# A change to a kernel

A Trainium2 kernel in Tile for eight cores. Each change is traced through the code before it is run; then its result is given, and at the end why.

## The inputs

From the reference program:

~~~python
kernel_name = 'mk_conv_seq_d2_conv_nchw512_da11cf'
def setup_float32(seed: int = 0):
    np.random.seed(seed)
    _w = jnp.asarray
    def _rec_inputs():
        import jax
        import jax.numpy as jnp
        _gk = jax.random.key(0)
        x = -0.0002928 + 1 * jax.random.normal(jax.random.fold_in(_gk, 1), (8, 512, 32, 32), jnp.float32)
        return x
    x = _rec_inputs()
    def _L0_conv_setup():
        import jax, jax.numpy as jnp
        import numpy as np
        import math
        C = 512
        NUM_HEADS = 8
        HEAD_DIM = C // NUM_HEADS
        GROUPS = 8
        EPS = 1e-05
        key = jax.random.key(0)
        ks = jax.random.split(key, 7)
        B, H, W = (8, 32, 32)
        x = jax.random.normal(ks[0], (B, C, H, W), dtype=jnp.float32)
        gn_scale = jax.random.normal(ks[1], (C,), dtype=jnp.float32) * 0.02 + 1.0
        gn_bias = jax.random.normal(ks[2], (C,), dtype=jnp.float32) * 0.02
        qkv_w = jax.random.normal(ks[3], (3 * C, C), dtype=jnp.float32) / math.sqrt(C)
        qkv_b = jax.random.normal(ks[4], (3 * C,), dtype=jnp.float32) * 0.02
        proj_w = jax.random.normal(ks[5], (C, C), dtype=jnp.float32) / math.sqrt(C)
        proj_b = jax.random.normal(ks[6], (C,), dtype=jnp.float32) * 0.02
        return {'x': x, 'gn_scale': gn_scale, 'gn_bias': gn_bias, 'qkv_w': qkv_w, 'qkv_b': qkv_b, 'proj_w': proj_w, 'proj_b': proj_b}
    _L0_conv_all = _L0_conv_setup()
    _L0_conv_in = {k: v for k, v in _L0_conv_all.items() if k in ('gn_scale', 'gn_bias', 'qkv_w', 'qkv_b', 'proj_w', 'proj_b', )}
    del _L0_conv_all
    def _L1_conv_setup():
        import jax, jax.numpy as jnp
        import numpy as np
        NUM_HEADS = 8
        NUM_GROUPS = 32
        EPS = 1e-05
        key = jax.random.key(0)
        ks = jax.random.split(key, 7)
        B, C, H, W = (8, 512, 32, 32)
        x = jax.random.normal(ks[0], (B, C, H, W), dtype=jnp.float32)
        gn_w = jnp.ones((C,), dtype=jnp.float32)
        gn_b = jnp.zeros((C,), dtype=jnp.float32)
        qkv_w = jax.random.normal(ks[1], (3 * C, C), dtype=jnp.float32) * (1.0 / np.sqrt(C))
        qkv_b = jnp.zeros((3 * C,), dtype=jnp.float32)
        proj_w = jax.random.normal(ks[2], (C, C), dtype=jnp.float32) * (1.0 / np.sqrt(C))
        proj_b = jnp.zeros((C,), dtype=jnp.float32)
        return {'x': x, 'gn_w': gn_w, 'gn_b': gn_b, 'qkv_w': qkv_w, 'qkv_b': qkv_b, 'proj_w': proj_w, 'proj_b': proj_b}
    _L1_conv_all = _L1_conv_setup()
    _L1_conv_in = {k: v for k, v in _L1_conv_all.items() if k in ('gn_w', 'gn_b', 'qkv_w', 'qkv_b', 'proj_w', 'proj_b', )}
    del _L1_conv_all
    return {
        "x": x,
        "L0_conv_gn_scale": _L0_conv_in["gn_scale"],
        "L0_conv_gn_bias": _L0_conv_in["gn_bias"],
        "L0_conv_qkv_w": _L0_conv_in["qkv_w"],
        "L0_conv_qkv_b": _L0_conv_in["qkv_b"],
        "L0_conv_proj_w": _L0_conv_in["proj_w"],
        "L0_conv_proj_b": _L0_conv_in["proj_b"],
        "L1_conv_gn_w": _L1_conv_in["gn_w"],
        "L1_conv_gn_b": _L1_conv_in["gn_b"],
        "L1_conv_qkv_w": _L1_conv_in["qkv_w"],
        "L1_conv_qkv_b": _L1_conv_in["qkv_b"],
        "L1_conv_proj_w": _L1_conv_in["proj_w"],
        "L1_conv_proj_b": _L1_conv_in["proj_b"],
    }
def setup_inputs():
    return {k: jnp.asarray(v).astype(jnp.bfloat16) for k, v in setup_float32(0).items()}
~~~

## The kernel

This version passes the check below.

~~~python
from concourse import bass, mybir
from concourse.libnrt import get_dma_mask_from_physical, logical_to_physical_core_id
from concourse.masks import make_identity
F32 = mybir.dt.float32
BF = mybir.dt.bfloat16
ACT = mybir.ActivationFunctionType
ALU = mybir.AluOpType
ET = mybir.EngineType
GROUPS8 = [list(range(8))]
def input_shard_spec():
    return {"x": (("core_a", "core_b", "hbm"), None, None, None)}
def kernel(tc, ins, outs):
    nc = tc.nc
    out = outs[0]
    lay = [
        dict(g=ins["L0_conv_gn_scale"], b=ins["L0_conv_gn_bias"], qw=ins["L0_conv_qkv_w"], qb=ins["L0_conv_qkv_b"],
             pw=ins["L0_conv_proj_w"], pb=ins["L0_conv_proj_b"], gs=64),
        dict(g=ins["L1_conv_gn_w"], b=ins["L1_conv_gn_b"], qw=ins["L1_conv_qkv_w"], qb=ins["L1_conv_qkv_b"],
             pw=ins["L1_conv_proj_w"], pb=ins["L1_conv_proj_b"], gs=16),
    ]
    x_in = ins["x"].rearrange("b (t p) h w -> (b t) p (h w)", p=128)
    ov = out.rearrange("b (t p) h w -> p b t (h w)", p=128)
    with (
        tc.sbuf_pool(name="const", bufs=1) as cp,
        tc.sbuf_pool(name="work", bufs=2) as wp,
        tc.psum_pool(name="ps", bufs=2) as ps,
        tc.psum_pool(name="pav", bufs=1) as pav,
        tc.psum_pool(name="pmm", bufs=3) as pmm,
        tc.manual_schedule(engines={ET.PE, ET.Activation, ET.Pool, ET.SP}),
    ):
        xs = [cp.tile([128, 1024], BF, name=f"x{t}") for t in range(4)]
        vrow = [cp.tile([24, 128], BF, name=f"vrow{l}") for l in range(2)]
        def vload(l):
            for k, off, n in (("g", 0, 4), ("b", 4, 4), ("qb", 12, 12), ("pb", 8, 4)):
                nc.gpsimd.dma_start(out=vrow[l][off:off + n, :], in_=lay[l][k].rearrange("(n p) -> n p", p=128))
        wq = [cp.tile([128, 4, 1536], BF, name=f"wq{l}") for l in range(2)]
        wpj = [cp.tile([128, 4, 512], BF, name=f"wp{l}") for l in range(2)]
        def wload(l, r0, n):
            nc.sync.dma_start_transpose(out=wq[l][:, :, r0:r0 + n], in_=lay[l]["qw"][r0:r0 + n, :])
        for t in range(4):
            (nc.sync if t % 2 == 0 else nc.scalar).dma_start(out=xs[t][:], in_=x_in[t])
        vload(0)
        wload(0, 512, 128)
        wload(0, 0, 128)
        wload(0, 1024, 256)
        wload(0, 640, 384)
        wload(0, 128, 384)
        wload(0, 1280, 256)
        nc.sync.dma_start_transpose(out=wpj[0][:], in_=lay[0]["pw"][:, :])
        wload(1, 512, 512)
        wload(1, 0, 512)
        wload(1, 1024, 512)
        nc.sync.dma_start_transpose(out=wpj[1][:], in_=lay[1]["pw"][:, :])
        wz = cp.tile([128, 256], BF, name="wz")
        nc.vector.memset(wz[:], 0.0)
        mh = cp.tile([128, 4], F32, name="mh")
        nc.vector.memset(mh[:], -0.5)
        c8 = cp.tile([128, 4, 2], F32, name="c8")
        nc.vector.memset(c8[:], 0.0)
        nc.vector.memset(c8[:, :, 1:2], 1e-5)
        ident = cp.tile([128, 128], BF, name="ident")
        make_identity(nc, ident[:])
        gm = []
        for l in range(2):
            gs = lay[l]["gs"]
            m = cp.tile([128, 128], F32, name=f"gm{l}")
            nc.gpsimd.memset(m[:], 1.0 / gs)
            mv = m[:].rearrange("p (g s) -> p g s", s=gs)
            nc.gpsimd.affine_select(out=mv, in_=mv, pattern=[[-gs, 128 // gs], [0, gs]], compare_op=ALU.is_ge, fill=0.0,
                                    base=0, channel_multiplier=1)
            nc.gpsimd.affine_select(out=mv, in_=mv, pattern=[[gs, 128 // gs], [0, gs]], compare_op=ALU.is_ge, fill=0.0,
                                    base=gs - 1, channel_multiplier=-1)
            gm.append(m)
        gms = cp.tile([128, 128], F32, name="gms")
        gmq = cp.tile([128, 128], F32, name="gmq")
        vtl = [[cp.tile([128, 4, 2, 65], BF, name=f"v{p}{h}") for h in range(2)] for p in range(4)]
        for p in range(4):
            for h in range(2):
                nc.gpsimd.memset(vtl[p][h][:, :, :, 64:65], 1.0)
        vec = [cp.tile([128, 24], F32, name=f"vec{l}") for l in range(2)]
        vecb = [cp.tile([128, 24], BF, name=f"vecb{l}") for l in range(2)]
        def vec_setup(l):
            tpv = pmm.tile([128, 24], BF, tag="mm", name=f"tpv{l}")
            nc.tensor.transpose(out=tpv[:], in_=vrow[l][:], identity=ident[0:24, 0:24])
            nc.vector.tensor_copy(vec[l][:], tpv[:])
            nc.vector.tensor_copy(vecb[l][:], vec[l][:])
        def warm(k, pool=pmm, tag="mm"):
            w = pool.tile([128, 256], F32, tag=tag, name="warm")
            for _ in range(k):
                nc.tensor.matmul(w[:], lhsT=wz[:, 0:128], rhs=wz[:], start=True, stop=True)
        xn = [cp.tile([128, 1024], BF, name=f"xn{t}") for t in range(4)]
        qt = [cp.tile([128, 1024], BF, name=f"q{p}") for p in range(4)]
        kt = [cp.tile([128, 1024], BF, name=f"k{p}") for p in range(4)]
        at = [cp.tile([128, 1024], BF, name=f"at{p}") for p in range(4)]
        y0 = [cp.tile([128, 1024], BF, name=f"y{t}") for t in range(4)]
        yo = [cp.tile([128, 4, 256], BF, name=f"yo{k}") for k in range(4)]
        rv = [cp.tile([128, 8, 4, 256], BF, name=f"rv{k}") for k in range(4)]
        pieces = [(k, slice(0, 4)) for k in range(3)] + [(3, slice(o, o + 2)) for o in (0, 2)]
        chunks = [(0, 256), (256, 256), (512, 256), (768, 128), (896, 128)]
        rcs = cp.tile([128, 2, 64], F32, name="rcs")
        flg = cp.tile([2, 8], F32, name="flg")
        flr = cp.tile([2, 8, 8], F32, name="flr")
        ones = cp.tile([128, 2], F32, name="ones")
        nc.vector.memset(ones[:], 1.0)
        sA = [cp.tile([128, 4, 2], F32, name=f"sA{l}") for l in range(2)]
        st1 = cp.tile([128, 4, 2, 6], F32, name="st1")
        sL = [cp.tile([128, 4, 2], F32, name=f"sL{k}") for k in range(3)]
        def stats_bn(src, n):
            st = wp.tile([128, max(n // 512, 1), 6], F32, tag="st", bufs=4)
            for h in range(max(n // 512, 1)):
                nc.vector.bn_stats(out=st[:, h, :], in_=src[:, h * 512:min(n, (h + 1) * 512)])
            return st
        def stats_fin(st, dst):
            nc.vector.bn_aggr(out=dst, in_=st[:])
            nc.vector.scalar_tensor_tensor(out=dst[:, 1:2], in0=dst[:, 0:1], scalar=dst[:, 0:1], in1=dst[:, 1:2],
                                           op0=ALU.mult, op1=ALU.add)
        def gn_coef(l, pg, a4, b4, t0=0, t1=4):
            n, ts = t1 - t0, slice(t0, t1)
            g8 = wp.tile([128, n, 2], F32, tag=f"g8{t0}")
            nc.vector.tensor_tensor(out=g8[:], in0=pg, in1=c8[:, ts, :], op=ALU.add)
            ve = wp.tile([128, n], F32, tag=f"ve{t0}")
            nc.vector.tensor_tensor(out=ve[:], in0=g8[:, :, 0], in1=g8[:, :, 0], op=ALU.mult)
            nc.vector.tensor_tensor(out=ve[:], in0=g8[:, :, 1], in1=ve[:], op=ALU.subtract)
            return lambda: gn_coef2(l, g8, ve, a4, b4, t0, t1)
        def gn_coef2(l, g8, ve, a4, b4, t0, t1):
            n, ts = t1 - t0, slice(t0, t1)
            gam, bet = vec[l][:, t0:t1], vec[l][:, 4 + t0:4 + t1]
            rs = wp.tile([128, n], F32, tag=f"rs{t0}")
            nc.gpsimd.tensor_tensor(out=rs[:], in0=ve[:], in1=mh[:, ts], op=ALU.pow)
            mg = wp.tile([128, n], F32, tag=f"mg{t0}")
            nc.vector.tensor_tensor(out=mg[:], in0=g8[:, :, 0], in1=gam, op=ALU.mult)
            def post():
                nc.vector.tensor_tensor(out=b4[:, ts], in0=rs[:], in1=mg[:], op=ALU.mult)
                nc.vector.tensor_tensor(out=a4[:, ts], in0=rs[:], in1=gam, op=ALU.mult)
                nc.vector.tensor_tensor(out=b4[:, ts], in0=bet, in1=b4[:, ts], op=ALU.subtract)
            return post
        def gn_apply(src, a4, b4, t, h, on_act=False):
            c = slice(h * 512, (h + 1) * 512)
            if on_act:
                nc.scalar.activation(out=xn[t][:, c], in_=src[t][:, c], func=ACT.Identity, scale=a4[:, t:t + 1],
                                     bias=b4[:, t:t + 1])
            else:
                nc.vector.tensor_scalar(out=xn[t][:, c], in0=src[t][:, c], scalar1=a4[:, t:t + 1],
                                        scalar2=b4[:, t:t + 1], op0=ALU.mult, op1=ALU.add)
        def gn_finish(l, pg, src):
            a4 = wp.tile([128, 4], F32, tag="a4")
            b4 = wp.tile([128, 4], F32, tag="b4")
            gn_coef(l, pg, a4, b4)()()
            for h in range(2):
                for t in (3, 0, 1, 2):
                    gn_apply(src, a4, b4, t, h, t == 3)
        pbxs = [cp.tile([128, 4], F32, name=f"pbx{l}") for l in range(2)]
        def pbias(l, pool=pmm, tag="mm"):
            pb = pool.tile([128, 4], F32, tag=tag, name="pb")
            for o in range(4):
                for c in range(4):
                    nc.tensor.matmul(pb[:, o:o + 1], lhsT=wpj[l][:, c, o * 128:(o + 1) * 128],
                                     rhs=vecb[l][:, 20 + c:21 + c], start=(c == 0), stop=(c == 3))
            nc.vector.tensor_add(pbxs[l][:], pb[:], vec[l][:, 8:12])
        def qk_mm(l, which, p, h, mm, c):
            o0 = (0 if which == "q" else 512) + p * 128
            nc.tensor.matmul(mm[:], lhsT=wq[l][:, c, o0:o0 + 128], rhs=xn[c][:, h * 512:(h + 1) * 512],
                             start=(c == 0), stop=(c == 3))
        def qk_evac(l, which, p, h, mm, on_act=False):
            dstt = qt[p] if which == "q" else kt[p]
            bcol = 12 + (0 if which == "q" else 4) + p
            if on_act:
                nc.scalar.activation(out=dstt[:, h * 512:(h + 1) * 512], in_=mm[:], func=ACT.Identity,
                                     bias=vec[l][:, bcol:bcol + 1])
            else:
                nc.vector.tensor_scalar(out=dstt[:, h * 512:(h + 1) * 512], in0=mm[:],
                                        scalar1=vec[l][:, bcol:bcol + 1], scalar2=None, op0=ALU.add)
        def qk_group(l, which, p, h):
            mm = pmm.tile([128, 512], F32, tag="mm", name="mm")
            for c in range(4):
                qk_mm(l, which, p, h, mm, c)
                if c < 3:
                    yield 2
            qk_evac(l, which, p, h, mm)
            yield 2
        def qk_first(l):
            q0, k0, k1 = ((l, w, 0, h, pmm.tile([128, 512], F32, tag="mm", name="mm"))
                          for w, h in (("q", 0), ("k", 0), ("k", 1)))
            order = [(q0, 0), (k0, 0), (q0, 1), (k0, 1), (q0, 2), (k0, 2), (k1, 0), (k1, 1), (k0, 3), (q0, 3), (k1, 2),
                     (k1, 3)]
            for g, c in order:
                qk_mm(*g, c)
                if c == 3:
                    qk_evac(*g, on_act=g is q0)
        def v_group(l, p, h):
            mm = pmm.tile([128, 4, 128], F32, tag="mm", name="mm")
            for a in range(4):
                j = h * 4 + a
                for c in range(4):
                    nc.tensor.matmul(mm[:, a, :], lhsT=xn[c][:, j * 128:(j + 1) * 128],
                                     rhs=wq[l][:, c, 1024 + p * 128:1024 + (p + 1) * 128],
                                     start=(c == 0), stop=(c == 3))
                    if c % 2 and (a, c) != (3, 3):
                        yield 1
            nc.vector.tensor_copy(vtl[p][h][:, :, :, 0:64], mm[:].rearrange("p a (e d) -> p a e d", d=64))
            yield 1
        def proj_mm(l, mm, o, i, n, pairs, shared=False):
            for p in pairs:
                nc.tensor.matmul(mm, lhsT=wpj[l][:, p, o * 128:(o + 1) * 128], rhs=at[p][:, i:i + n],
                                 start=(p == 0 and not (shared and o % 2)), stop=(p == 3), skip_group_check=shared)
        def proj_evac(l, src, dst, mm, o, i, n, accum=None):
            nc.vector.scalar_tensor_tensor(out=dst(o, i, n), in0=mm, scalar=pbxs[l][:, o:o + 1],
                                           in1=src[o][:, i:i + n], op0=ALU.add, op1=ALU.add, accum_out=accum)
        def proj(l, src, dst, after_proj, o, i, n, accum=None):
            mm = pmm.tile([128, 512], F32, tag="mm", name="mm")
            for p in range(4):
                proj_mm(l, mm[:, :n], o, i, n, [p])
                if p < 3:
                    yield n // 256
            proj_evac(l, src, dst, mm[:, :n], o, i, n, accum)
            after_proj(o, i, n)
            yield n // 256
        def layer(l, src, dst, after_proj):
            pbx = pbxs[l]
            if l == 0:
                units = [(p, 256 * q, 256) for p in range(2) for q in range(4)]
                units += [(p, i, n) for i, n in chunks for p in (2, 3)]
            else:
                units = [(p, 256 * q, 256) for p in range(2) for q in range(3)]
                units += [(p, 256 * q, 256) for q in range(3) for p in (2, 3)]
                units += [(0, 768, 256), (1, 768, 256)]
                units += [(p, i, n) for i, n in chunks[3:] for p in (2, 3)]
            steps = [(u, b) for u, (p, i, n) in enumerate(units) for b in range(n // 128)]
            first = {units[u][:2]: n for n, (u, b) in reversed(list(enumerate(steps)))}
            def tail_mm(pms, i, pairs):
                for p in pairs:
                    for o in range(4):
                        nc.tensor.matmul(pms[o], lhsT=wpj[l][:, p, o * 128:(o + 1) * 128], rhs=at[p][:, i:i + 128],
                                         start=(p == 0 and (o == 0 or i == 896 and o == 2)), stop=(p == 3),
                                         skip_group_check=True)
            pm3 = []
            def tail_early():
                pm = pmm.tile([128, 4, 128], F32, tag="mm", name="pm3")
                pm3.extend(pm[:, o, :] for o in range(4))
                for p in (0, 1) if l == 0 else (0,):
                    tail_mm(pm3, 768, (p,))
                    yield 2
            fill = [(0, first[p, 0] + h - 2, qk_group(l, "k", p, h)) for p in range(1, 4) for h in range(2)]
            fill += [(0, first[p, 512 * h] - 2, qk_group(l, "q", p, h)) for p in range(4) for h in range(2) if p or h]
            fill += [(0, first[p, 0] + h, v_group(l, p, h)) for p in range(4) for h in range(2)]
            for i in (0, 256, 512):
                f = first[3, i] + 4
                fill += [(f, min(f + 3, 31), proj(l, src, dst, after_proj, o, i, 256,
                                                          sL[0][:, o, 0:1] if (l, i) == (0, 512) else None))
                         for o in range(4)]
            fill.append((24, 28, tail_early()) if l == 0 else (28, 30, tail_early()))
            fill.sort(key=lambda f: f[1])
            done = [0]
            def filler(n):
                marks = (((-1, 0), (1, 16), (19, 156), (24, 176), (29, 204), (31, 220)) if l == 0 else
                         ((-1, 0), (1, 16), (15, 152), (21, 180), (30, 218), (31, 218)))
                for (n0, g0), (n1, g1) in zip(marks, marks[1:]):
                    if n0 < n <= n1:
                        goal = g0 + (g1 - g0) * (n - n0) / (n1 - n0)
                while fill:
                    early, last, work = fill[0]
                    if n < early or (done[0] >= goal and n < last):
                        break
                    try:
                        done[0] += next(work)
                    except StopIteration:
                        fill.pop(0)
            qk_first(l)
            if l == 0:
                pbias_now = {15: lambda: pbias(0), 3: lambda: vec_setup(1)}
            else:
                pbias_now = {}
            state = {}
            def s_step(u, b):
                p, i, n = units[u]
                w = 512 // n
                for a in range(2):
                    s = ps.tile([128, 2, w, n], F32, tag="s", name="s")
                    for jj in range(w):
                        j = (b * 2 + a) * w + jj
                        for e in range(2):
                            nc.tensor.matmul(s[:, e, jj, :], lhsT=kt[p][e * 64:(e + 1) * 64, j * 128:(j + 1) * 128],
                                             rhs=qt[p][e * 64:(e + 1) * 64, i:i + n], start=True, stop=True)
                    pt = wp.tile([128, 2, w, n], BF, tag="p", bufs=8, name="p")
                    nc.scalar.activation(out=pt[:], in_=s[:], func=ACT.Exp, scale=0.125)
                    state[u, b, a] = pt
            roff = [sum(n for _, _, n in units[:u]) // 64 for u in range(len(units))]
            def av_step(u, b, halves=(0, 1), pool=pav, tag="av"):
                p, i, n = units[u]
                w, nt = 512 // n, n // 128
                if b == 0 and 0 in halves:
                    state[u, "av"] = pool.tile([128, 2, nt, 65], F32, tag=tag, name=f"av{l}_{u}")
                av = state[u, "av"]
                for a in halves:
                    pt = state.pop((u, b, a))
                    for jj in range(w):
                        j = (b * 2 + a) * w + jj
                        for e in range(2):
                            for it in range(nt):
                                nc.tensor.matmul(av[:, e, it, :], lhsT=pt[:, e, jj, it * 128:(it + 1) * 128],
                                                 rhs=vtl[p][j // 4][:, j % 4, e, :],
                                                 start=(j == 0 and it == 0 and e == 0),
                                                 stop=(j == 7), skip_group_check=True)
                if b == nt - 1 and 1 in halves:
                    an = wp.tile([128, nt, 128], BF, tag="an", name="an")
                    rc = rcs[:, l, roff[u]:roff[u] + 2 * nt].rearrange("p (e t o) -> p e t o", e=2, o=1)
                    nc.vector.reciprocal(out=rc, in_=av[:, :, :, 64:65])
                    nc.vector.tensor_tensor(out=an[:].rearrange("p t (e d) -> p e t d", e=2), in0=av[:, :, :, 0:64],
                                            in1=rc.to_broadcast([128, 2, nt, 64]), op=ALU.mult)
                    state[u, "an"] = an
            def tr(u):
                p, i, n = units[u]
                an = state.pop((u, "an"))
                if l == 0 and p < 3 and n == 256:
                    for it in range(2):
                        nc.sync.dma_start_transpose(out=at[p][:, i + it * 128:i + (it + 1) * 128], in_=an[:, it, :])
                    return
                tp = pmm.tile([128, n], BF, tag="mm", name="tp")
                for it in range(n // 128):
                    nc.tensor.transpose(out=tp[:, it * 128:(it + 1) * 128], in_=an[:, it, :], identity=ident[:])
                nc.vector.tensor_copy(at[p][:, i:i + n], tp[:])
            LAG = 2
            N = len(steps)
            pend_tr = []
            for n in range(N):
                s_step(*steps[n])
                if n >= LAG:
                    av_step(*steps[n - LAG])
                    if pend_tr and pend_tr[0][0] <= n:
                        tr(pend_tr.pop(0)[1])
                    u, b = steps[n - LAG]
                    if b == units[u][2] // 128 - 1:
                        pend_tr.append((n + 1, u))
                if n in pbias_now:
                    pbias_now[n]()
                filler(n)
            assert not fill
            (_, u13), = pend_tr
            u14, u15 = u13 + 1, u13 + 2
            def tail_evac(pms, i, k, on_act):
                for o in range(4):
                    acc = sL[k][:, o, 0:1] if l == 0 else None
                    if o not in on_act:
                        proj_evac(l, src, dst, pms[o], o, i, 128, acc)
                    else:
                        nc.scalar.activation(out=dst(o, i, 128), in_=pms[o], func=ACT.Identity,
                                             bias=pbx[:, o:o + 1], accum_out=acc)
                for o in range(4):
                    after_proj(o, i, 128)
            av_step(*steps[N - 2], pool=pmm, tag="mm")
            tr(u13)
            av_step(*steps[N - 1])
            for o in range(4):
                after_proj(o, 512, 256, True)
            pm4 = [ps.tile([128, 2, 128], F32, tag="s", name=f"pm4{h}") for h in range(2)]
            pm4 = [pm4[o // 2][:, o % 2, :] for o in range(4)]
            tail_mm(pm3, 768, (2,) if l == 0 else (1, 2))
            tr(u14)
            tr(u15)
            tail_mm(pm3, 768, (3,))
            tail_evac(pm3, 768, 1, ())
            tail_mm(pm4, 896, (0, 1, 2))
            for o in (2, 3):
                nc.tensor.matmul(pm4[o], lhsT=ident[:], rhs=src[o][:, 896:1024], start=False, stop=False,
                                 skip_group_check=True)
            tail_mm(pm4, 896, (3,))
            tail_evac(pm4, 896, 2, (2, 3))
        warm(32)
        def act_stats(src, dst):
            junk = wp.tile([128, 1024], BF, tag="junk", bufs=4)
            n = src.shape[1]
            nc.scalar.activation(out=junk[:, :n], in_=src, func=ACT.Identity, scale=1.0 / 1024, accum_out=dst[:, 0:1])
            junk = wp.tile([128, 1024], BF, tag="junk", bufs=4)
            nc.scalar.activation(out=junk[:, :n], in_=src, func=ACT.Square, scale=1.0 / 32, accum_out=dst[:, 1:2])
        s3 = cp.tile([128, 2], F32, name="s3")
        act_stats(xs[1][:], sA[0][:, 1, :])
        act_stats(xs[3][:, 512:1024], s3[:])
        a4 = wp.tile([128, 4], F32, tag="a4")
        b4 = wp.tile([128, 4], F32, tag="b4")
        with tc.manual_schedule(engines={ET.DVE}):
            stats_fin(stats_bn(xs[0], 1024), sA[0][:, 0, :])
            stats_fin(stats_bn(xs[2], 1024), sA[0][:, 2, :])
            pg = pmm.tile([128, 3, 2], F32, tag="mm", name="pg0")
            nc.tensor.matmul(pg[:], lhsT=gm[0][:], rhs=sA[0][:, 0:3, :], start=True, stop=True)
            st3 = stats_bn(xs[3], 512)
            coef2 = gn_coef(0, pg[:], a4, b4, 0, 3)
            stats_fin(st3, sA[0][:, 3, :])
            nc.vector.scalar_tensor_tensor(out=sA[0][:, 3, :], in0=sA[0][:, 3, :], scalar=0.5, in1=s3[:], op0=ALU.mult,
                                           op1=ALU.add)
            vec_setup(0)
            warm(3)
            pg = pmm.tile([128, 1, 2], F32, tag="mm", name="pg03")
            nc.tensor.matmul(pg[:], lhsT=gm[0][:], rhs=sA[0][:, 3:4, :], start=True, stop=True)
            post = coef2()
            warm(8)
            post()
            gn_apply(xs, a4, b4, 0, 0)
            post3 = gn_coef(0, pg[:], a4, b4, 3, 4)()
            gn_apply(xs, a4, b4, 1, 0)
            gn_apply(xs, a4, b4, 2, 0)
            post3()
            for t in range(3):
                gn_apply(xs, a4, b4, t, 1, True)
            for h in range(2):
                gn_apply(xs, a4, b4, 3, h)
        vload(1)
        nc.gpsimd.tensor_scalar(out=gms[:], in0=gm[1][:], scalar1=1.0 / 1024, scalar2=None, op0=ALU.mult)
        nc.gpsimd.tensor_scalar(out=gmq[:], in0=gm[1][:], scalar1=0.5, scalar2=None, op0=ALU.mult)
        def after0(o, i, n, late=False):
            if i < 512:
                nc.vector.bn_stats(out=st1[:, o, i // 256, :], in_=y0[o][:, i:i + n])
                if i == 256:
                    d = sA[1][:, o, :]
                    nc.vector.bn_aggr(out=d, in_=st1[:, o])
                    nc.vector.scalar_tensor_tensor(out=d[:, 1:2], in0=d[:, 0:1], scalar=d[:, 0:1], in1=d[:, 1:2],
                                                   op0=ALU.mult, op1=ALU.add)
            elif i > 512 or late:
                junk = wp.tile([128, 1024], BF, tag="junk", bufs=4)
                acc = sL[max((i - 640) // 128, 0)][:, o, 1:2]
                if i == 896 and o < 3:
                    nc.vector.scalar_tensor_tensor(out=junk[:, 0:n], in0=y0[o][:, i:i + n], scalar=1.0,
                                                   in1=y0[o][:, i:i + n], op0=ALU.mult, op1=ALU.mult, accum_out=acc)
                else:
                    nc.scalar.activation(out=junk[:, 0:n], in_=y0[o][:, i:i + n], func=ACT.Square, accum_out=acc)
        layer(0, xs, lambda o, i, n: y0[o][:, i:i + n], after0)
        p1 = pmm.tile([128, 4, 2], F32, tag="mm", name="pg1")
        nc.tensor.matmul(p1[:], lhsT=gmq[:], rhs=sA[1][:], start=True, stop=False, skip_group_check=True)
        pbias(1)
        for k in range(3):
            if k == 2:
                warm(4)
            nc.tensor.matmul(p1[:], lhsT=gms[:], rhs=sL[k][:], start=False, stop=(k == 2), skip_group_check=True)
        warm(18)
        gn_finish(1, p1[:], y0)
        with tc.collective(replica_groups=GROUPS8, shared_outs=[*(r[:] for r in rv), flr[:]],
                           sems=2 * len(pieces) + 1) as cc:
            def send():
                for arm in tc.SwitchCoreId([ET.Pool, ET.SP], n=128):
                    rank = arm.logical % 8
                    base = arm.logical - rank
                    dst = logical_to_physical_core_id(base)
                    for s, (k, os) in enumerate(pieces):
                        if rank:
                            cc.remote_dma(rv[k][:, rank, os].rearrange("p a b -> p (a b)"),
                                          yo[k][:, os].rearrange("p a b -> p (a b)"),
                                          remote_sem=cc.sems[2 * s + rank // 4], pid=dst % 8, routing_id=arm.pa.rid,
                                          dma_engine_mask=get_dma_mask_from_physical(arm.pa.phys % 128, dst))
                    inc = cc.remote_dma_broadcast_einops(flr[:], flg[:], remote_sem=cc.sems[-1],
                                                         repeat="R p f -> S p R f")
                    for s, (k, os) in enumerate(pieces if rank == 0 else ()):
                        if s == 0:
                            cc.wait_entry_barrier(synchronizes=[rv[k][:]])
                        for h, rs in enumerate((range(1, 4), range(4, 8))):
                            total = sum(bin(get_dma_mask_from_physical(logical_to_physical_core_id(base + r),
                                                                       dst)).count("1") for r in rs)
                            cc.wait_inc(cc.sems[2 * s + h], total, acquire=[rv[k][:, rs.start:rs.stop, os]])
                            for o in range(os.start, os.stop):
                                c = slice(k * 256, (k + 1) * 256)
                                if h == 0:
                                    nc.sync.dma_start(out=ov[:, 0, o, c], in_=yo[k][:, o, :])
                                nc.sync.dma_start(out=ov[:, rs.start:rs.stop, o, c], in_=rv[k][:, rs.start:rs.stop, o, :])
                return inc
            def dst1(o, i, n):
                return yo[i // 256][:, o, i % 256:i % 256 + n]
            layer(1, y0, dst1, lambda *a: None)
            mx = wp.tile([128, 2], F32, tag="mx")
            nc.vector.tensor_reduce(out=mx[:, 0:1], in_=rcs[:], axis=mybir.AxisListType.XY, op=ALU.max)
            nc.vector.tensor_reduce(out=mx[:, 1:2], in_=rcs[:], axis=mybir.AxisListType.XY, op=ALU.min)
            nc.vector.tensor_scalar(out=mx[:, 0:1], in0=mx[:, 0:1], scalar1=1e25, scalar2=None, op0=ALU.is_le)
            nc.vector.scalar_tensor_tensor(out=mx[:, 0:1], in0=mx[:, 1:2], scalar=1e-30, in1=mx[:, 0:1], op0=ALU.is_ge,
                                           op1=ALU.mult)
            pf = pmm.tile([2, 1], F32, tag="mm", name="pf")
            nc.tensor.matmul(pf[:], lhsT=ones[:], rhs=mx[:, 0:1], start=True, stop=True)
            nc.vector.tensor_copy(flg[:], pf[:].to_broadcast([2, 8]))
            cc.wait_inc(cc.sems[-1], send(), acquire=[flr[:]])
        low = wp.tile([2, 1], F32, tag="low")
        nc.vector.tensor_reduce(out=low[:], in_=flr[:], axis=mybir.AxisListType.XY, op=ALU.min)
        bad = cp.tile([2, 1], mybir.dt.int32, name="bad")
        nc.vector.tensor_scalar(out=bad[:], in0=low[:], scalar1=127.5, scalar2=None, op0=ALU.is_lt)
        unsafe = nc.values_load(bad[0:1, 0:1], min_val=0, max_val=1)
        def slow_layer(l, src, dst):
            for t in range(4):
                stats_fin(stats_bn(src[t], 1024), sA[l][:, t, :])
            pg = pmm.tile([128, 4, 2], F32, tag="mm", name="pgs")
            nc.tensor.matmul(pg[:], lhsT=gm[l][:], rhs=sA[l][:], start=True, stop=True)
            gn_finish(l, pg[:], src)
            todo = [qk_group(l, w, p, h) for w in ("q", "k") for p in range(4) for h in range(2)]
            todo += [v_group(l, p, h) for p in range(4) for h in range(2)]
            for g in todo:
                for _ in g:
                    pass
            for p in range(4):
                for i in range(0, 1024, 128):
                    an = wp.tile([128, 2, 128], BF, tag="an", name="an")
                    for e in range(2):
                        r = slice(e * 64, (e + 1) * 64)
                        s = ps.tile([128, 2, 512], F32, tag="s", name="s")
                        for h in range(2):
                            nc.tensor.matmul(s[:, h, :], lhsT=qt[p][r, i:i + 128], rhs=kt[p][r, h * 512:(h + 1) * 512],
                                             start=True, stop=True)
                        m = wp.tile([128, 2], F32, tag="m")
                        nc.vector.tensor_reduce(out=m[:, 0:1], in_=s[:], axis=mybir.AxisListType.XY, op=ALU.max)
                        nc.vector.tensor_scalar(out=m[:, 0:1], in0=m[:, 0:1], scalar1=-0.125, scalar2=None, op0=ALU.mult)
                        pt = wp.tile([128, 8, 128], BF, tag="p", bufs=8, name="p")
                        nc.scalar.activation(out=pt[:].rearrange("p a b -> p (a b)"), in_=s[:].rearrange("p a b -> p (a b)"),
                                             func=ACT.Exp, scale=0.125, bias=m[:, 0:1], accum_out=m[:, 1:2])
                        tp = pmm.tile([128, 8, 128], BF, tag="mm", name="tps")
                        for j in range(8):
                            nc.tensor.transpose(out=tp[:, j, :], in_=pt[:, j, :], identity=ident[:])
                        pj = wp.tile([128, 8, 128], BF, tag="p", bufs=8, name="p")
                        nc.vector.tensor_copy(pj[:], tp[:])
                        av = pav.tile([128, 64], F32, tag="av", name="avs")
                        for j in range(8):
                            nc.tensor.matmul(av[:], lhsT=pj[:, j, :], rhs=vtl[p][j // 4][:, j % 4, e, 0:64], start=(j == 0),
                                             stop=(j == 7))
                        nc.vector.reciprocal(out=m[:, 1:2], in_=m[:, 1:2])
                        nc.vector.tensor_scalar(out=an[:, 0, r], in0=av[:], scalar1=m[:, 1:2], scalar2=None, op0=ALU.mult)
                    tq = pmm.tile([128, 128], BF, tag="mm", name="tq")
                    nc.tensor.transpose(out=tq[:], in_=an[:, 0, :], identity=ident[:])
                    nc.vector.tensor_copy(at[p][:, i:i + 128], tq[:])
            for o in range(4):
                for i, n in chunks:
                    for _ in proj(l, src, dst, lambda *a: None, o, i, n):
                        pass
        with tc.If(unsafe, preferred_fallthrough_block=False):
            slow_layer(0, xs, lambda o, i, n: y0[o][:, i:i + n])
            slow_layer(1, y0, dst1)
            with tc.collective(replica_groups=GROUPS8, shared_outs=[r[:] for r in rv], sems=len(rv)) as c2:
                for k in range(4):
                    inc = c2.remote_dma_broadcast_einops(rv[k][:].rearrange("p r a b -> p r (a b)"),
                                                         yo[k][:].rearrange("p a b -> p (a b)"), remote_sem=c2.sems[k],
                                                         repeat="R p f -> S p R f")
                    c2.wait_inc(c2.sems[k], inc, acquire=[rv[k][:]])
                    for o in range(4):
                        nc.sync.dma_start(out=ov[:, :, o, k * 256:(k + 1) * 256], in_=rv[k][:, :, o, :])
~~~

## The check

Each version is built for the chip and then run in the instruction-level simulator with its race detector on. The run must end, and the outputs must be finite and agree with the reference within bounds. A version can fail by a data race, a semaphore race, a deadlock, NaN or inf, wrong values, a read of memory that it has not written, or a refusal by the build. The simulator fills memory that was never written with NaN and refuses most reads of bytes that still belong to an earlier tile. Tile gives a tile its slot at its first write; tiles of one tag take their slots in the order in which the code first writes them, while other ready work may be reordered; a deadlock over slots is found when the kernel is built.

## Change 1, to the kernel above

~~~diff
--- before.py
+++ after.py
@@ -325,9 +325,9 @@
             for n in range(N):
                 s_step(*steps[n])
                 if n >= LAG:
-                    av_step(*steps[n - LAG])
                     if pend_tr and pend_tr[0][0] <= n:
                         tr(pend_tr.pop(0)[1])
+                    av_step(*steps[n - LAG])
                     u, b = steps[n - LAG]
                     if b == units[u][2] // 128 - 1:
                         pend_tr.append((n + 1, u))
@@ -349,12 +349,12 @@
                     after_proj(o, i, 128)
             av_step(*steps[N - 2], pool=pmm, tag="mm")
             tr(u13)
+            tail_mm(pm3, 768, (2,) if l == 0 else (1, 2))
             av_step(*steps[N - 1])
             for o in range(4):
                 after_proj(o, 512, 256, True)
             pm4 = [ps.tile([128, 2, 128], F32, tag="s", name=f"pm4{h}") for h in range(2)]
             pm4 = [pm4[o // 2][:, o % 2, :] for o in range(4)]
-            tail_mm(pm3, 768, (2,) if l == 0 else (1, 2))
             tr(u14)
             tr(u15)
             tail_mm(pm3, 768, (3,))
@@ -417,8 +417,9 @@
             elif i > 512 or late:
                 junk = wp.tile([128, 1024], BF, tag="junk", bufs=4)
                 acc = sL[max((i - 640) // 128, 0)][:, o, 1:2]
-                if i == 896 and o < 3:
-                    nc.vector.scalar_tensor_tensor(out=junk[:, 0:n], in0=y0[o][:, i:i + n], scalar=1.0,
+                if i == 896 and o < 3 or i == 768 and o >= 2:
+                    eng = nc.vector if i == 896 else nc.gpsimd
+                    eng.scalar_tensor_tensor(out=junk[:, 0:n], in0=y0[o][:, i:i + n], scalar=1.0,
                                                    in1=y0[o][:, i:i + n], op0=ALU.mult, op1=ALU.mult, accum_out=acc)
                 else:
                     nc.scalar.activation(out=junk[:, 0:n], in_=y0[o][:, i:i + n], func=ACT.Square, accum_out=acc)
~~~

### Trace

1. The diff, in order.
 - Hunk 1, main loop: `tr(pend_tr.pop(0)[1])` moves ahead of `av_step(*steps[n - LAG])`. It touches tag "an" (2 slots), tag "mm" (3 slots), `at`, tag "av" (1 slot).
 - Hunk 2, tail: `tail_mm(pm3, 768, (2,) if l == 0 else (1, 2))` moves ahead of `av_step(*steps[N - 1])`. It touches the PSUM tile pm3, `at[1]`, `at[2]`, `wpj`.
 - Hunk 3, `after0`: for i == 768 and o in {2, 3} the square sum goes from ScalarE to `nc.gpsimd.scalar_tensor_tensor` with `accum_out`. It touches tag "junk" (4 slots), `y0`, `sL[1][:, o, 1:2]`.

2. Hunk 1, popping. An entry is `(n + 1, u)`, appended after both calls at step n. At n+1 `tr(u)` runs. The old order ran `av_step` of the next unit first, then `tr(u)`. Units have 2 steps (n=256) or 1 step (n=128). For 2-step units, u ends at step n and the next unit's "an" is written at n+2, so `tr(u)` comes before it in either order. For unit 14, the one 1-step unit that the loop pops, the next "an" is written at n+1: formerly before `tr(u)`, now after. Does the key `(u, "an")` exist at the pop? It was set at step n, so yes.

3. Hunk 1, slots. "an" has 2 buffers; reading one earlier only shortens lifetimes. "av" has one slot: at u's last step the reciprocal and multiply read it, and the next unit's first matmul waits for them. A `tr(u)` that is on PE, placed before that matmul, needs `an` from the same multiply, which depends on nothing later. With "mm", tile tp takes its slot at the transpose; its predecessors in the ring are mostly fill groups and earlier tp tiles, whose work was issued earlier or is still open. Can an open fill group hold the slot needed by tp? Fill is run serially by `filler`, with one generator open, plus pm3 at the end. `filler` runs after both calls, so the number of open "mm" tiles at `tr` is as before. No cycle arises.

4. The remaining pend after the loop: `(_, u13), = pend_tr` needs exactly one. N = sum of n/128 = 32 for layer 0: 8·2 + 6·2 + 4·1 = 32 steps, 18 units. Last loop n = 31 handles steps[29], a 1-step unit (units 14..17 occupy 28..31), so pend gets unit 15 and unit 14 was popped at 31. One remains. Step 30 appended unit 14 with mark 31, and it pops at 31 before `av_step` now. Count unchanged.

5. Hunk 2: which `at` columns does the moved matmul read? `at[p][:, 768:896]`, p = 2 for l = 0. Units 14..17 are (2,768), (3,768), (2,896), (3,896). (2,768) is unit 14, transposed at n = 31. u13 is unit 15 = (3,768), transposed just before the move target. For l = 1, p = 1 needs unit (1,768,256), number 13, ending at step 27 and transposed by n = 30; p = 2 needs unit 14. All are written before. `tail_early` has started pm3 (p = 0, o = 0 has start) because fill was asserted empty.

6. Hunk 2, slots. `av_step(N-2)` takes an "mm" tile, `tr(u13)` tp another, pm3 the third. Moving matmuls on pm3 allocates nothing. Next "mm" is tp for `tr(u14)`, taking the slot of av(N-2)'s tile, freed by its reciprocal and multiply. Bank sharing: pm3 fills its own 2 KiB bank, and av uses another. The order p = 2, then 3 with stop is preserved.

7. Hunk 3, condition precedence: `i == 896 and o < 3 or i == 768 and o >= 2`, so four calls remain intended: 896/o<3 on VectorE, 768/o in {2,3} on gpsimd. Slice i = 768, n = 128: junk [128,128] BF, in SBUF; `y0` BF in SBUF; accumulator `sL[1][:, o, 1:2]` since (768-640)//128 = 1. No PSUM operand, so the GpSimd PSUM ban is not met.

8. Is the instruction legal on GpSimd? Does Pool have `scalar_tensor_tensor` with an accumulator? Everywhere else in the kernel the compute instructions on Pool are `memset`, `affine_select`, `tensor_tensor` and `tensor_scalar`; every `scalar_tensor_tensor` and every `accum_out` sits on VectorE or ScalarE. The Trainium skill's VectorE microarchitecture describes the accumulator output as a DVE feature: a per-partition accumulator, and an accumulating op as two instructions with an accumulator read. Its GPSIMD reference lists `memset`, `tensor_copy`, `tensor_tensor`, `iota` and custom code, and names no such fused op or accumulator. The Trainium skill does not say outright that Pool refuses it. The operand form is therefore unsupported by any printed line.

9. Ordering for hunk 3, if accepted: `y0` writes by `proj_evac` on VectorE precede by tracked dependency; the PE read of `sL[1]` waits on Pool by tracked dependency. The junk ring of 4 is released by its own accessors. Values are the same sum of squares.

10. Weighing: the two reorderings close on lines in steps 4 to 6. The riskiest item is the Pool `scalar_tensor_tensor` with `accum_out`, met at build before anything runs. The forecast is a refusal by the build, with a pass as the alternative should Pool accept the op.

Verdict before the run: the build refuses it (chance of passing: 30 in 100).

### Result

The version was refused by the build.

~~~text
ValueError: I-1840: Engine Pool is invalid for TensorScalarPtr instruction. Must be DVE. A scalar_tensor_tensor runs only on the Vector engine (DVE), and the compiler refuses the program. Use nc.vector.scalar_tensor_tensor
~~~

## Trying a fix

Step 8 found it: I-1840 names Pool and `TensorScalarPtr`, which is `eng.scalar_tensor_tensor` when `i == 768` and `eng` is `nc.gpsimd`. A repair needs an engine that takes the fused square sum yet relieves ScalarE; `nc.vector` already runs this exact form at `i == 896`.

~~~diff
--- before.py
+++ after.py
@@ -419,6 +419,5 @@
                 acc = sL[max((i - 640) // 128, 0)][:, o, 1:2]
                 if i == 896 and o < 3 or i == 768 and o >= 2:
-                    eng = nc.vector if i == 896 else nc.gpsimd
-                    eng.scalar_tensor_tensor(out=junk[:, 0:n], in0=y0[o][:, i:i + n], scalar=1.0,
+                    nc.vector.scalar_tensor_tensor(out=junk[:, 0:n], in0=y0[o][:, i:i + n], scalar=1.0,
                                                    in1=y0[o][:, i:i + n], op0=ALU.mult, op1=ALU.mult, accum_out=acc)
                 else:
~~~

The last Pool `scalar_tensor_tensor` is gone, and the VectorE form is the one that passes at `i == 896`. Two short instructions join VectorE, in code order after the four evacuations, of which those of o = 2 and 3 feed them; the "junk" count stays the same. The refusal may have hidden a fault in the moved `tr` or `tail_mm`, but each follows the writes of what it reads and adds no tile, so a pass is likely. Chance of passing: 91 in 100.

The patched version passed the check.

The pass confirms that VectorE takes both square sums at `i == 768`, so the patch cures the fault for the check; it was not run on a chip. ScalarE stays relieved of both sums and no ordering is added. What is given up is the placement on Pool, since VectorE now carries them. Hunks 1 and 2 passed along with it, and neither was tested alone.

## Why change 1 failed

The deciding rule comes from the build's message: a `scalar_tensor_tensor` runs only on the Vector engine. It is a rule about engine and instruction, so SBUF operands do not help. Before the change the call was written directly on `nc.vector` and was reached only with o < 3 in the last column slice, while the other square sums of `after0` that use `junk` went to the ScalarE `Square` activation.

On a chip. The build refuses this version, so no program exists and nothing reaches a chip.

The trace in hindsight. The forecast was right. Step 8 decided it, noting that every other `scalar_tensor_tensor` sat off Pool; it also held `accum_out` in suspicion, which the message does not blame.

Step 7 is false in "so four calls remain intended": three for i = 896 plus two for i = 768 make five.

Step 2 is false in saying of every 2-step unit that the next unit's "an" is written at n+2: unit 13 ends at n = 29 and 1-step unit 14 writes its "an" at n = 30, the iteration in which `tr(13)` runs.

The patched version keeps both reorderings of hunks 1 and 2 and passes, so the check found no fault in them together, as steps 3 to 6 concluded.

To carry over. When a change moves an instruction to another engine, as through `eng = ... else nc.gpsimd`, check that the engine accepts that instruction at all before checking memory and order.
